# A change to a kernel

A Trainium2 kernel in Tile. Each change is traced through the code before it is run; then its result is given, and at the end why.

## The reference

~~~python
import numpy as np
import jax
import jax.numpy as jnp
def _softmax(x, axis=-1):
    return jax.nn.softmax(x, axis=axis)
def _gelu(x):
    return jax.nn.gelu(x, approximate=True)
def _silu(x):
    return jax.nn.silu(x)
def _sigmoid(x):
    return jax.nn.sigmoid(x)
def _layernorm(x, axis=-1, eps=1e-05):
    m = jnp.mean(x, axis=axis, keepdims=True)
    v = jnp.var(x, axis=axis, keepdims=True)
    return (x - m) / jnp.sqrt(v + eps)
def _scatter_add(tgt, idx, src, axis=0):
    return tgt.at[idx].add(src)
def _segment_sum(src, seg, n):
    return jax.ops.segment_sum(src, seg, n)
kernel_name = 'mk_flamingo_gated_d1_seqx_r8_c08aa6'
def setup_inputs(seed: int=0):
    np.random.seed(seed)
    _w = jnp.asarray
    def _rec_inputs():
        import jax
        import jax.numpy as jnp
        _rk = jax.random.key(seed)
        x = -0.000125 + 0.9999 * jax.random.normal(jax.random.fold_in(_rk, 1), (128, 64, 128), jnp.float32)
        _lenS = 64 - jax.random.randint(jax.random.fold_in(_rk, 7), (128,), 0, max(1, 64 // 4) + 1, jnp.int32)
        _lenS2 = 64 - jax.random.randint(jax.random.fold_in(_rk, 8), (128,), 0, max(1, 64 // 4) + 1, jnp.int32)
        _ctx_1024P = jax.random.normal(jax.random.fold_in(_rk, 11), (128, 16, 128), jnp.float32)
        _ctx_1024c = jax.random.dirichlet(jax.random.fold_in(_rk, 511), 0.3 * jnp.ones((16,), jnp.float32), (128, 64))
        _ctx_1024t = jnp.einsum('bsk,bkd->bsd', _ctx_1024c, _ctx_1024P)
        _ctx_1024t = _ctx_1024t * jax.lax.rsqrt(jnp.mean(jnp.square(_ctx_1024t)) + 1e-12) * 0.953939
        ctx_1024 = -1.52775e-05 + 0.999936 * (_ctx_1024t + 0.3 * jax.random.normal(jax.random.fold_in(_rk, 611), (128, 64, 128), jnp.float32))
        _g = jax.random.normal(jax.random.fold_in(_rk, 9001), (2, 1), jnp.float32)
        _g = jnp.sign(_g) * jnp.maximum(jnp.abs(_g), 1.0) + (_g == 0) * 1.0
        g_xattn = _g[0]
        g_ffn = _g[1]
        return (x, ctx_1024, g_xattn, g_ffn)
    x, ctx_1024, g_xattn, g_ffn = _rec_inputs()
    def _L0_xattn_setup():
        import jax, jax.numpy as jnp
        import numpy as np
        import math
        NHEADS = 16
        CAUSAL = True
        NEG_INF = -1e+18
        key = jax.random.key(seed)
        kq, kk, kv = jax.random.split(key, 3)
        B, S, D = (4, 1024, 128)
        q = jax.random.normal(kq, (B, S, D), dtype=jnp.float32)
        k = jax.random.normal(kk, (B, S, D), dtype=jnp.float32)
        v = jax.random.normal(kv, (B, S, D), dtype=jnp.float32)
        return {'q': q, 'k': k, 'v': v}
    _L0_xattn_all = _L0_xattn_setup()
    _L0_xattn_in = {k: v for k, v in _L0_xattn_all.items() if k in ()}
    del _L0_xattn_all
    def _L0_ffn_setup():
        import jax, jax.numpy as jnp
        import numpy as np
        D, H, E, K, S = (128, 256, 8, 2, 1)
        B, L = (4, 256)
        key = jax.random.key(seed)
        ks = jax.random.split(key, 9)
        std = 0.02
        return {'x': jax.random.normal(ks[0], (B, L, D), dtype=jnp.float32), 'router_w': jax.random.normal(ks[1], (E, D), dtype=jnp.float32) * std, 'experts_bias': jnp.zeros((E,), dtype=jnp.float32), 'w1': jax.random.normal(ks[2], (E, D, H), dtype=jnp.float32) * std, 'w3': jax.random.normal(ks[3], (E, D, H), dtype=jnp.float32) * std, 'w2': jax.random.normal(ks[4], (E, H, D), dtype=jnp.float32) * std, 'sw1': jax.random.normal(ks[5], (S, D, H), dtype=jnp.float32) * std, 'sw3': jax.random.normal(ks[6], (S, D, H), dtype=jnp.float32) * std, 'sw2': jax.random.normal(ks[7], (S, H, D), dtype=jnp.float32) * std}
    _L0_ffn_all = _L0_ffn_setup()
    _L0_ffn_in = {k: v for k, v in _L0_ffn_all.items() if k in ('router_w', 'experts_bias', 'w1', 'w3', 'w2', 'sw1', 'sw3', 'sw2')}
    del _L0_ffn_all
    return {'x': x, 'ctx_1024': ctx_1024, 'g_xattn': g_xattn, 'g_ffn': g_ffn, 'L0_ffn_router_w': _L0_ffn_in['router_w'], 'L0_ffn_experts_bias': _L0_ffn_in['experts_bias'], 'L0_ffn_w1': _L0_ffn_in['w1'], 'L0_ffn_w3': _L0_ffn_in['w3'], 'L0_ffn_w2': _L0_ffn_in['w2'], 'L0_ffn_sw1': _L0_ffn_in['sw1'], 'L0_ffn_sw3': _L0_ffn_in['sw3'], 'L0_ffn_sw2': _L0_ffn_in['sw2']}
def reference(x, ctx_1024, g_xattn, g_ffn, L0_ffn_router_w, L0_ffn_experts_bias, L0_ffn_w1, L0_ffn_w3, L0_ffn_w2, L0_ffn_sw1, L0_ffn_sw3, L0_ffn_sw2):
    import jax
    import jax.numpy as jnp
    def _L0_xattn_ref(q, k, v):
        import jax, jax.numpy as jnp
        import numpy as np
        import math
        NHEADS = 16
        CAUSAL = True
        NEG_INF = -1e+18
        B, S, D = q.shape
        hd = D // NHEADS
        qh = q.reshape(B, S, NHEADS, hd)
        kh = k.reshape(B, S, NHEADS, hd)
        vh = v.reshape(B, S, NHEADS, hd)
        scores = jnp.einsum('bsqd,bskd->bsqk', qh, kh) / math.sqrt(hd)
        if CAUSAL:
            mask = jnp.tril(jnp.ones((NHEADS, NHEADS), dtype=bool))
            scores = jnp.where(mask, scores, jnp.asarray(NEG_INF, scores.dtype))
        attn = jax.nn.softmax(scores, axis=-1)
        out = jnp.einsum('bsqk,bskd->bsqd', attn, vh)
        return out.reshape(B, S, D)
    def _L0_ffn_ref(x, router_w, experts_bias, w1, w3, w2, sw1, sw3, sw2):
        import jax, jax.numpy as jnp
        import numpy as np
        D, H, E, K, S = (128, 256, 8, 2, 1)
        B, L = (4, 256)
        b, l, d = x.shape
        xf = x.reshape(-1, d)
        sg = jnp.einsum('td,sdh->tsh', xf, sw1)
        su = jnp.einsum('td,sdh->tsh', xf, sw3)
        shared_out = jnp.einsum('tsh,shd->td', jax.nn.silu(sg) * su, sw2)
        logits = xf @ router_w.T + experts_bias
        rw, sel = jax.lax.top_k(logits, K)
        rw = jax.nn.softmax(rw.astype(jnp.float32), axis=-1).astype(x.dtype)
        cw = (jax.nn.one_hot(sel, E, dtype=x.dtype) * rw[..., None]).sum(axis=1)
        g = jnp.einsum('td,edh->teh', xf, w1)
        u = jnp.einsum('td,edh->teh', xf, w3)
        eo = jax.nn.silu(g) * u
        moe_out = jnp.einsum('te,teh,ehd->td', cw, eo, w2)
        return (moe_out + shared_out).reshape(b, l, d)
    x = x + jnp.tanh(g_xattn[0]) * _L0_xattn_ref(_layernorm(x, axis=-1), ctx_1024, ctx_1024)
    x = x + jnp.tanh(g_ffn[0]) * _L0_ffn_ref(_layernorm(x, axis=-1), L0_ffn_router_w, L0_ffn_experts_bias, L0_ffn_w1, L0_ffn_w3, L0_ffn_w2, L0_ffn_sw1, L0_ffn_sw3, L0_ffn_sw2)
    return x
_drawn_inputs = setup_inputs
def setup_inputs(seed=0):
    import zlib
    import numpy as np
    out = dict(_drawn_inputs(seed))
    spreads = {'L0_ffn_experts_bias': (0.0, 0.8)}
    factors = {'L0_ffn_router_w': 8.0,
     'L0_ffn_w1': 8.0,
     'L0_ffn_w3': 8.0,
     'L0_ffn_w2': 8.0,
     'L0_ffn_sw1': 8.0,
     'L0_ffn_sw3': 8.0,
     'L0_ffn_sw2': 8.0}
    for name, (base, spread) in spreads.items():
        noise = np.random.default_rng([zlib.crc32(name.encode()), seed]).standard_normal(out[name].shape)
        drawn = base * np.exp(spread * noise) if base else spread * noise
        out[name] = jnp.asarray(drawn.astype(out[name].dtype))
    for name, factor in factors.items():
        out[name] = (out[name] * factor).astype(out[name].dtype)
    return out
~~~

## The kernel

This version passes the check below.

~~~python
import math
from contextlib import ExitStack
import concourse.bass as bass
import concourse.tile as tile
from concourse import mybir
from concourse.masks import make_identity
from concourse._compat import with_exitstack
FP = mybir.dt.float32
AF = mybir.ActivationFunctionType
ALU = mybir.AluOpType
AX = mybir.AxisListType
PSUM = bass.MemoryType.PSUM
P = 128
D = 128
H = 256
E = 8
NH = 16
HD = D // NH
J = 4
G = P * J
QB = 4
NB = NH // QB
NKS = [QB * (b + 1) for b in range(NB)]
OFFS = [sum(QB * n for n in NKS[:b]) for b in range(NB)]
NS = sum(QB * n for n in NKS)
EPS = 1e-5
NEG_INF = -1e18
LOWEST = -3e38
@with_exitstack
def kernel_body(
    ctx: ExitStack,
    tc: tile.TileContext,
    x: bass.AP,
    ctx_in: bass.AP,
    g_xattn: bass.AP,
    g_ffn: bass.AP,
    router_w: bass.AP,
    experts_bias: bass.AP,
    w1: bass.AP,
    w3: bass.AP,
    w2: bass.AP,
    sw1: bass.AP,
    sw3: bass.AP,
    sw2: bass.AP,
    out: bass.AP,
):
    nc = tc.nc
    B, L, _ = x.shape
    NG = B * L // G
    xg = x.rearrange("b l d -> (b l) d").rearrange("(g p j) d -> g p j d", p=P, j=J)
    cg = ctx_in.rearrange("b l d -> (b l) d").rearrange("(g p j) d -> g p j d", p=P, j=J)
    og = out.rearrange("b l d -> (b l) d").rearrange("(g p j) d -> g p j d", p=P, j=J)
    const = ctx.enter_context(tc.tile_pool(name="const", bufs=1))
    io = ctx.enter_context(tc.tile_pool(name="io", bufs=3))
    att = ctx.enter_context(tc.tile_pool(name="att", bufs=2))
    big = ctx.enter_context(tc.tile_pool(name="big", bufs=2))
    small = ctx.enter_context(tc.tile_pool(name="small", bufs=3))
    ffn = ctx.enter_context(tc.tile_pool(name="ffn", bufs=3))
    ps_up = ctx.enter_context(tc.tile_pool(name="ps_up", bufs=2, space=PSUM))
    ps_dn = ctx.enter_context(tc.tile_pool(name="ps_dn", bufs=2, space=PSUM))
    ps_m = ctx.enter_context(tc.tile_pool(name="ps_m", bufs=2, space=PSUM))
    loaded = {}
    def load(g):
        xt = io.tile([P, J, D], FP, tag="xt", name=f"xt_{g}")
        ct = io.tile([P, J, D], FP, tag="ct", name=f"ct_{g}")
        nc.sync.dma_start(out=xt, in_=xg[g])
        nc.sync.dma_start(out=ct, in_=cg[g])
        loaded[g] = (xt, ct)
    load(0)
    rw = const.tile([E, D], FP, name="rw")
    nc.scalar.dma_start(out=rw, in_=router_w)
    gx = const.tile([P, 1], FP, name="gx")
    nc.scalar.dma_start(out=gx, in_=g_xattn.partition_broadcast(P))
    gf = const.tile([P, 1], FP, name="gf")
    nc.scalar.dma_start(out=gf, in_=g_ffn.partition_broadcast(P))
    eb = const.tile([P, E], FP, name="eb")
    nc.scalar.dma_start(out=eb, in_=experts_bias.partition_broadcast(P))
    w1s = const.tile([P, E + 1, H], FP, name="w1s")
    w3s = const.tile([P, E + 1, H], FP, name="w3s")
    w2s = const.tile([P, E + 1, H // P, D], FP, name="w2s")
    nc.scalar.dma_start(out=w1s[:, E, :], in_=sw1[0])
    nc.scalar.dma_start(out=w3s[:, E, :], in_=sw3[0])
    nc.scalar.dma_start(out=w2s[:, E], in_=sw2[0].rearrange("(c p) d -> p c d", p=P))
    for lo in range(0, E, 4):
        hi = lo + 4
        nc.scalar.dma_start(out=w1s[:, lo:hi, :], in_=w1[lo:hi].rearrange("e d h -> d e h"))
        nc.scalar.dma_start(out=w3s[:, lo:hi, :], in_=w3[lo:hi].rearrange("e d h -> d e h"))
        for e in range(lo, hi):
            nc.sync.dma_start(out=w2s[:, e], in_=w2[e].rearrange("(c p) d -> p c d", p=P))
    ident = const.tile([P, P], FP, name="ident")
    make_identity(nc, ident)
    mhalf = const.tile([P, J], FP, name="mhalf")
    nc.gpsimd.memset(mhalf, -0.5)
    rank = const.tile([P, E], FP, name="rank")
    for e in range(E):
        nc.gpsimd.memset(rank[:, e : e + 1], float(E - e))
    later = const.tile([P, QB, QB], FP, name="later")
    later_f = later.rearrange("p q k -> p (q k)")
    nc.gpsimd.memset(later_f, 0.0)
    nc.gpsimd.affine_select(
        out=later_f,
        in_=later_f,
        pattern=[[1, QB], [-1, QB]],
        compare_op=ALU.is_ge,
        fill=NEG_INF,
        base=0,
        channel_multiplier=0,
    )
    later_b = later.unsqueeze(1).to_broadcast([P, J, QB, QB])
    tgx = const.tile([P, 1], FP, name="tgx")
    nc.scalar.activation(tgx, gx, AF.Tanh)
    tgf = const.tile([P, 1], FP, name="tgf")
    nc.scalar.activation(tgf, gf, AF.Tanh)
    rwT = const.tile([P, E], FP, name="rwT")
    rwp = ps_m.tile([P, E], FP, tag="psm", name="rwp")
    nc.tensor.transpose(rwp, rw, ident[:E, :E])
    nc.vector.tensor_copy(rwT, rwp)
    rank_b = rank.unsqueeze(1).to_broadcast([P, J, E])
    eb_b = eb.unsqueeze(1).to_broadcast([P, J, E])
    def layernorm(dst, src, g, which):
        st = small.tile([P, J, 6], FP, tag=f"st{which}", name=f"st{which}_{g}")
        mv = small.tile([P, J, 2], FP, tag=f"mv{which}", name=f"mv{which}_{g}")
        for j in range(J):
            nc.vector.bn_stats(st[:, j, :], src[:, j, :])
        for j in range(J):
            nc.vector.bn_aggr(mv[:, j, :], st[:, j, :])
        ve = small.tile([P, J], FP, tag=f"ve{which}", name=f"ve{which}_{g}")
        nc.vector.tensor_scalar(ve, mv[:, :, 1], EPS, None, ALU.add)
        rs = small.tile([P, J], FP, tag=f"rs{which}", name=f"rs{which}_{g}")
        nc.gpsimd.tensor_tensor(rs, ve, mhalf, ALU.pow)
        for j in range(J):
            nc.vector.tensor_scalar(
                dst[:, j, :], src[:, j, :], mv[:, j, 0:1], rs[:, j : j + 1],
                ALU.subtract, ALU.mult,
            )
    ready = {}
    def prepare(g):
        xt, ct = loaded.pop(g)
        if g + 1 < NG:
            load(g + 1)
        q = att.tile([P, J, D], FP, tag="q", name=f"q_{g}")
        layernorm(q, xt, g, "a")
        vT = att.tile([P, J, HD, NH], FP, tag="vT", name=f"vT_{g}")
        nc.scalar.copy(vT, ct.rearrange("p j (k d) -> p j d k", d=HD))
        yield
        pr = big.tile([P, J, NS * HD], FP, tag="pr", name=f"pr_{g}")
        for j in range(J):
            for b, nk in enumerate(NKS):
                nc.vector.tensor_tensor(
                    pr[:, j, OFFS[b] * HD : (OFFS[b] + QB * nk) * HD].rearrange(
                        "p (q k d) -> p q k d", q=QB, d=HD
                    ),
                    q[:, j, b * QB * HD : (b + 1) * QB * HD]
                    .rearrange("p (q d) -> p q d", d=HD)
                    .unsqueeze(2)
                    .to_broadcast([P, QB, nk, HD]),
                    ct[:, j, : nk * HD]
                    .rearrange("p (k d) -> p k d", d=HD)
                    .unsqueeze(1)
                    .to_broadcast([P, QB, nk, HD]),
                    ALU.mult,
                )
            yield
        s = att.tile([P, J, NS], FP, tag="s", name=f"s_{g}")
        nc.vector.tensor_reduce(
            s.rearrange("p j n -> p (j n)"),
            pr.rearrange("p j (n d) -> p (j n) d", d=HD),
            AX.X,
            ALU.add,
        )
        yield
        def rows(t, b):
            return t[:, :, OFFS[b] : OFFS[b] + QB * NKS[b]].rearrange(
                "p j (q k) -> p j q k", q=QB
            )
        for b, nk in enumerate(NKS):
            diag = rows(s, b)[:, :, :, nk - QB : nk]
            nc.gpsimd.tensor_tensor(diag, diag, later_b, ALU.add)
        mx = small.tile([P, J, NH], FP, tag="mx", name=f"mx_{g}")
        for b, nk in enumerate(NKS):
            nc.vector.tensor_reduce(mx[:, :, b * QB : (b + 1) * QB], rows(s, b), AX.X, ALU.max)
        for b, nk in enumerate(NKS):
            nc.vector.tensor_tensor(
                rows(s, b),
                rows(s, b),
                mx[:, :, b * QB : (b + 1) * QB].unsqueeze(3).to_broadcast([P, J, QB, nk]),
                ALU.subtract,
            )
        pe = att.tile([P, J, NS], FP, tag="pe", name=f"pe_{g}")
        nc.scalar.activation(pe, s, AF.Exp, scale=1.0 / math.sqrt(HD))
        yield
        den = small.tile([P, J, NH], FP, tag="den", name=f"den_{g}")
        for b, nk in enumerate(NKS):
            nc.vector.tensor_reduce(den[:, :, b * QB : (b + 1) * QB], rows(pe, b), AX.X, ALU.add)
        rd = small.tile([P, J, NH], FP, tag="rd", name=f"rd_{g}")
        nc.vector.reciprocal(rd, den)
        nc.vector.tensor_scalar(rd, rd, tgx, None, ALU.mult)
        o = att.tile([P, J, D], FP, tag="o", name=f"o_{g}")
        pv = big.tile([P, J * NS * HD], FP, tag="pr", name=f"pv_{g}")
        for b, nk in enumerate(NKS):
            n = QB * HD * nk
            base = J * OFFS[b] * HD
            for j in range(J):
                nc.vector.tensor_tensor(
                    pv[:, base + j * n : base + (j + 1) * n].rearrange(
                        "p (q d k) -> p q d k", q=QB, d=HD
                    ),
                    pe[:, j, OFFS[b] : OFFS[b] + QB * nk]
                    .rearrange("p (q k) -> p q k", q=QB)
                    .unsqueeze(2)
                    .to_broadcast([P, QB, HD, nk]),
                    vT[:, j, :, :nk].unsqueeze(1).to_broadcast([P, QB, HD, nk]),
                    ALU.mult,
                )
            nc.vector.tensor_reduce(
                o[:, :, b * QB * HD : (b + 1) * QB * HD],
                pv[:, base : base + J * n].rearrange("p (j m k) -> p j m k", j=J, k=nk),
                AX.X,
                ALU.add,
            )
            yield
        o16 = o.rearrange("p j (h d) -> p (j h) d", d=HD)
        nc.vector.tensor_tensor(
            o16,
            o16,
            rd.rearrange("p j h -> p (j h)").unsqueeze(2).to_broadcast([P, J * NH, HD]),
            ALU.mult,
        )
        x1 = io.tile([P, J, D], FP, tag="x1", name=f"x1_{g}")
        nc.gpsimd.tensor_tensor(x1, o, xt, ALU.add)
        yield
        xn = att.tile([P, J, D], FP, tag="xn", name=f"xn_{g}")
        layernorm(xn, x1, g, "b")
        tp = ps_m.tile([P, J, P], FP, tag="psm", name=f"tp_{g}")
        for j in range(J):
            nc.tensor.transpose(tp[:, j, :], xn[:, j, :], ident)
        xT = att.tile([P, J, P], FP, tag="xT", name=f"xT_{g}")
        nc.scalar.copy(xT, tp)
        yield
        lp = ps_m.tile([P, J, E], FP, tag="psm", name=f"lp_{g}")
        for j in range(J):
            nc.tensor.matmul(lp[:, j, :], xT[:, j, :], rwT, start=True, stop=True)
        def r8(name):
            return small.tile([P, J, E], FP, tag=name, name=f"{name}_{g}")
        def r1(name):
            return small.tile([P, J], FP, tag=name, name=f"{name}_{g}")
        def wide(t):
            return t.unsqueeze(2).to_broadcast([P, J, E])
        lg = r8("lg")
        nc.vector.tensor_tensor(lg, lp, eb_b, ALU.add)
        def best(src, n):
            m, eq, r, sel = r1(f"m{n}"), r8(f"eq{n}"), r1(f"r{n}"), r8(f"sel{n}")
            nc.vector.tensor_reduce(m, src, AX.X, ALU.max)
            nc.vector.tensor_tensor(eq, src, wide(m), ALU.is_equal)
            nc.vector.tensor_tensor(eq, eq, rank_b, ALU.mult)
            nc.vector.tensor_reduce(r, eq, AX.X, ALU.max)
            nc.vector.tensor_tensor(sel, wide(r), rank_b, ALU.is_equal)
            return m, sel
        m1, sel1 = best(lg, 1)
        lg2 = r8("lg2")
        nc.vector.scalar_tensor_tensor(lg2, sel1, LOWEST, lg, ALU.mult, ALU.add)
        m2, sel2 = best(lg2, 2)
        df, ex, w_1, w_2 = r1("df"), r1("ex"), r1("w_1"), r1("w_2")
        nc.vector.tensor_tensor(df, m2, m1, ALU.subtract)
        nc.scalar.activation(ex, df, AF.Exp)
        nc.vector.tensor_scalar(w_1, ex, 1.0, None, ALU.add)
        nc.vector.reciprocal(w_1, w_1)
        nc.vector.tensor_scalar(w_1, w_1, tgf, None, ALU.mult)
        nc.vector.tensor_tensor(w_2, w_1, ex, ALU.mult)
        cw = r8("cw")
        nc.vector.tensor_tensor(sel1, sel1, wide(w_1), ALU.mult)
        nc.vector.tensor_tensor(sel2, sel2, wide(w_2), ALU.mult)
        nc.vector.tensor_tensor(cw, sel1, sel2, ALU.add)
        ready[g] = (x1, xT, cw)
        yield
    def up(g, e):
        x1, xT, cw = ready[g]
        rhs = xT.rearrange("p j t -> p (j t)")
        h = ffn.tile([P, H // P, G], FP, tag="h", name=f"h_{g}_{e}")
        for c in range(H // P):
            gp = ps_up.tile([P, G], FP, tag="gp", name=f"gp_{g}_{e}_{c}")
            nc.tensor.matmul(gp, w1s[:, e, c * P : (c + 1) * P], rhs, start=True, stop=True)
            upp = ps_up.tile([P, G], FP, tag="upp", name=f"up_{g}_{e}_{c}")
            nc.tensor.matmul(upp, w3s[:, e, c * P : (c + 1) * P], rhs, start=True, stop=True)
            sg = ffn.tile([P, G], FP, tag="sg", name=f"sg_{g}_{e}_{c}")
            nc.scalar.activation(sg, gp, AF.Silu)
            nc.vector.tensor_tensor(h[:, c, :], sg, upp, ALU.mult)
        return h
    acc = {}
    def down(g, e, h):
        x1, xT, cw = ready[g]
        op = ps_dn.tile([P, J, D], FP, tag="op", name=f"op_{g}_{e}")
        for j in range(J):
            for c in range(H // P):
                nc.tensor.matmul(
                    op[:, j, :],
                    h[:, c, j * P : (j + 1) * P],
                    w2s[:, e, c, :],
                    start=(c == 0),
                    stop=(c == H // P - 1),
                )
        if e == E:
            acc[g] = io.tile([P, J, D], FP, tag="acc", name=f"acc_{g}")
            nc.vector.scalar_tensor_tensor(acc[g], op, tgf, x1, ALU.mult, ALU.add)
            return
        for j in range(J):
            nc.vector.scalar_tensor_tensor(
                acc[g][:, j, :], op[:, j, :], cw[:, j, e : e + 1], acc[g][:, j, :],
                ALU.mult, ALU.add,
            )
        if e == E - 1:
            nc.sync.dma_start(out=og[g], in_=acc.pop(g))
    order = [E, *range(E)]
    for _ in prepare(0):
        pass
    pending = None
    for g in range(NG):
        parts = prepare(g + 1) if g + 1 < NG else iter(())
        for e in order:
            h = up(g, e)
            if pending is not None:
                down(*pending)
            pending = (g, e, h)
            for _ in range(2):
                next(parts, None)
        for _ in parts:
            pass
    down(*pending)
_INS = [
    "x", "ctx_1024", "g_xattn", "g_ffn", "L0_ffn_router_w", "L0_ffn_experts_bias",
    "L0_ffn_w1", "L0_ffn_w3", "L0_ffn_w2", "L0_ffn_sw1", "L0_ffn_sw3", "L0_ffn_sw2",
]
_OUTS = [((128, 64, 128), "float32")]
def kernel(**inputs):
    import numpy as _np
    import concourse.bacc as _bacc
    import concourse.tile as _tile
    from concourse import mybir as _mybir
    from concourse.bass_utils import run_bass_kernel_spmd as _run
    nc = _bacc.Bacc("TRN2", target_bir_lowering=False, num_devices=1)
    arrays, args = {}, []
    for name in _INS:
        a = _np.ascontiguousarray(inputs[name])
        arrays[f"in_{name}_dram"] = a
        args.append(
            nc.dram_tensor(
                f"in_{name}_dram", a.shape, _mybir.dt.from_np(a.dtype), kind="ExternalInput"
            ).ap()
        )
    for i, (shape, dtype) in enumerate(_OUTS):
        dt = _mybir.dt.from_np(_np.dtype(dtype))
        args.append(nc.dram_tensor(f"out_{i}_dram", shape, dt, kind="ExternalOutput").ap())
    with _tile.TileContext(nc) as tc:
        kernel_body(tc, *args)
    r = _run(nc, [arrays], core_ids=[0])
    got = tuple(r.results[0][f"out_{i}_dram"] for i in range(len(_OUTS)))
    return got[0]
~~~

## The check

Each version is built for the chip and then run in the instruction-level simulator with its race detector on. The run must end, and the outputs must be finite and agree with the reference within bounds. A version can fail by a data race, a semaphore race, a deadlock, NaN or inf, wrong values, a read of memory that it has not written, or a refusal by the build. The simulator fills memory that was never written with NaN and refuses most reads of bytes that still belong to an earlier tile. Tile gives a tile its slot at its first write; tiles of one tag take their slots in the order in which the code first writes them, while other ready work may be reordered; a deadlock over slots is found when the kernel is built.

## Change 1, to the kernel above

~~~diff
--- before.py
+++ after.py
@@ -6,18 +6,22 @@
 from concourse.masks import make_identity
 from concourse._compat import with_exitstack
 FP = mybir.dt.float32
+I32 = mybir.dt.int32
 AF = mybir.ActivationFunctionType
 ALU = mybir.AluOpType
 AX = mybir.AxisListType
 PSUM = bass.MemoryType.PSUM
+DRAM = bass.MemoryType.DRAM
 P = 128
 D = 128
 H = 256
 E = 8
+K = 2
 NH = 16
 HD = D // NH
 J = 4
 G = P * J
+KJ = K * J
 QB = 4
 NB = NH // QB
 NKS = [QB * (b + 1) for b in range(NB)]
@@ -26,6 +30,8 @@
 EPS = 1e-5
 NEG_INF = -1e18
 LOWEST = -3e38
+STAGES = [5, 4, 4, 3]
+WW = 2 * H + (H // P) * D
 @with_exitstack
 def kernel_body(
     ctx: ExitStack,
@@ -47,15 +53,19 @@
     nc = tc.nc
     B, L, _ = x.shape
     NG = B * L // G
+    assert sum(STAGES) == NG
     xg = x.rearrange("b l d -> (b l) d").rearrange("(g p j) d -> g p j d", p=P, j=J)
     cg = ctx_in.rearrange("b l d -> (b l) d").rearrange("(g p j) d -> g p j d", p=P, j=J)
     og = out.rearrange("b l d -> (b l) d").rearrange("(g p j) d -> g p j d", p=P, j=J)
     const = ctx.enter_context(tc.tile_pool(name="const", bufs=1))
+    dram = ctx.enter_context(tc.tile_pool(name="dram", bufs=1, space=DRAM))
     io = ctx.enter_context(tc.tile_pool(name="io", bufs=3))
     att = ctx.enter_context(tc.tile_pool(name="att", bufs=2))
     big = ctx.enter_context(tc.tile_pool(name="big", bufs=2))
     small = ctx.enter_context(tc.tile_pool(name="small", bufs=3))
-    ffn = ctx.enter_context(tc.tile_pool(name="ffn", bufs=3))
+    ffn = ctx.enter_context(tc.tile_pool(name="ffn", bufs=2))
+    wts = ctx.enter_context(tc.tile_pool(name="wts", bufs=3))
+    plans = ctx.enter_context(tc.tile_pool(name="plans", bufs=1))
     ps_up = ctx.enter_context(tc.tile_pool(name="ps_up", bufs=2, space=PSUM))
     ps_dn = ctx.enter_context(tc.tile_pool(name="ps_dn", bufs=2, space=PSUM))
     ps_m = ctx.enter_context(tc.tile_pool(name="ps_m", bufs=2, space=PSUM))
@@ -75,22 +85,31 @@
     nc.scalar.dma_start(out=gf, in_=g_ffn.partition_broadcast(P))
     eb = const.tile([P, E], FP, name="eb")
     nc.scalar.dma_start(out=eb, in_=experts_bias.partition_broadcast(P))
-    w1s = const.tile([P, E + 1, H], FP, name="w1s")
-    w3s = const.tile([P, E + 1, H], FP, name="w3s")
-    w2s = const.tile([P, E + 1, H // P, D], FP, name="w2s")
-    nc.scalar.dma_start(out=w1s[:, E, :], in_=sw1[0])
-    nc.scalar.dma_start(out=w3s[:, E, :], in_=sw3[0])
-    nc.scalar.dma_start(out=w2s[:, E], in_=sw2[0].rearrange("(c p) d -> p c d", p=P))
-    for lo in range(0, E, 4):
-        hi = lo + 4
-        nc.scalar.dma_start(out=w1s[:, lo:hi, :], in_=w1[lo:hi].rearrange("e d h -> d e h"))
-        nc.scalar.dma_start(out=w3s[:, lo:hi, :], in_=w3[lo:hi].rearrange("e d h -> d e h"))
-        for e in range(lo, hi):
-            nc.sync.dma_start(out=w2s[:, e], in_=w2[e].rearrange("(c p) d -> p c d", p=P))
+    w1s = const.tile([P, H], FP, name="w1s")
+    w3s = const.tile([P, H], FP, name="w3s")
+    w2s = const.tile([P, H // P, D], FP, name="w2s")
+    nc.scalar.dma_start(out=w1s, in_=sw1[0])
+    nc.scalar.dma_start(out=w3s, in_=sw3[0])
+    nc.scalar.dma_start(out=w2s, in_=sw2[0].rearrange("(c p) d -> p c d", p=P))
+    wall = dram.tile([E, P, WW], FP, name="wall")
+    nc.scalar.dma_start(out=wall[:, :, 0:H], in_=w1)
+    nc.scalar.dma_start(out=wall[:, :, H : 2 * H], in_=w3)
+    for c in range(H // P):
+        nc.scalar.dma_start(
+            out=wall[:, :, 2 * H + c * D : 2 * H + (c + 1) * D], in_=w2[:, c * P : (c + 1) * P, :]
+        )
     ident = const.tile([P, P], FP, name="ident")
     make_identity(nc, ident)
     mhalf = const.tile([P, J], FP, name="mhalf")
     nc.gpsimd.memset(mhalf, -0.5)
+    ones = const.tile([P, P], FP, name="ones")
+    nc.gpsimd.memset(ones, 1.0)
+    before = const.tile([P, P], FP, name="before")
+    nc.gpsimd.memset(before, 1.0)
+    nc.gpsimd.affine_select(
+        out=before, in_=before, pattern=[[1, P]], compare_op=ALU.is_gt, fill=0.0,
+        base=0, channel_multiplier=-1,
+    )
     rank = const.tile([P, E], FP, name="rank")
     for e in range(E):
         nc.gpsimd.memset(rank[:, e : e + 1], float(E - e))
@@ -107,6 +126,9 @@
         channel_multiplier=0,
     )
     later_b = later.unsqueeze(1).to_broadcast([P, J, QB, QB])
+    chain = const.tile([P, E, KJ + 1], FP, name="chain")
+    nc.gpsimd.memset(chain, 1.0)
+    nc.gpsimd.memset(chain[:, :, 0:1], 0.0)
     tgx = const.tile([P, 1], FP, name="tgx")
     nc.scalar.activation(tgx, gx, AF.Tanh)
     tgf = const.tile([P, 1], FP, name="tgf")
@@ -117,6 +139,47 @@
     nc.vector.tensor_copy(rwT, rwp)
     rank_b = rank.unsqueeze(1).to_broadcast([P, J, E])
     eb_b = eb.unsqueeze(1).to_broadcast([P, J, E])
+    base = const.tile([P, NG, J, D], FP, name="base")
+    mm = const.tile([P, NG, E, KJ + 1], FP, name="mm")
+    wt12 = const.tile([P, NG, K, J], FP, name="wt12")
+    slot_in = const.tile([P, NG, KJ], I32, name="slot_in")
+    slot_f = const.tile([P, NG, KJ], FP, name="slot_f")
+    slot_out = const.tile([P, NG, KJ], I32, name="slot_out")
+    stage_of, first, groups = {}, [], []
+    for s, n in enumerate(STAGES):
+        first.append(len(stage_of))
+        groups.append(list(range(len(stage_of), len(stage_of) + n)))
+        for g in groups[s]:
+            stage_of[g] = s
+    CAP = [n * G for n in STAGES]
+    NBK = [2 * n * G // P + E - 1 for n in STAGES]
+    NBK = [n + n % 2 for n in NBK]
+    REG = [c + P for c in CAP]
+    xs = [dram.tile([E * REG[s], D], FP, name=f"xs{s}") for s in range(len(STAGES))]
+    ys = [dram.tile([NBK[s] * P, D], FP, name=f"ys{s}") for s in range(len(STAGES))]
+    MMAX = max(CAP) // P
+    NBMAX = max(NBK)
+    iota_i = const.tile([P, max(NBMAX, MMAX)], I32, name="iota_i")
+    nc.gpsimd.iota(iota_i, pattern=[[1, max(NBMAX, MMAX)]], base=0, channel_multiplier=0)
+    bidx = const.tile([P, NBMAX], FP, name="bidx")
+    nc.vector.tensor_scalar(bidx, iota_i[:, :NBMAX], 1.0, None, ALU.add)
+    full = const.tile([P, MMAX], FP, name="full")
+    nc.vector.tensor_scalar(full, iota_i[:, :MMAX], float(P), None, ALU.mult)
+    eidx = const.tile([P, E], FP, name="eidx")
+    nc.vector.tensor_scalar(eidx, rank, -1.0, float(E), ALU.mult, ALU.add)
+    eoff = {}
+    for reg in sorted(set(REG)):
+        eoff[reg] = const.tile([P, E], FP, name=f"eoff{reg}")
+        nc.vector.tensor_scalar(eoff[reg], eidx, float(reg), float(P), ALU.mult, ALU.add)
+    zeros = const.tile([P, D], FP, name="zeros")
+    nc.gpsimd.memset(zeros, 0.0)
+    puts = {}
+    for s in range(len(STAGES)):
+        puts[s] = []
+        for e in range(E):
+            put = nc.sync.dma_start(out=xs[s][e * REG[s] : e * REG[s] + P, :], in_=zeros)
+            puts[s].append(put.ins)
+            tc.add_to_no_dep_group(f"put{s}", put.ins)
     def layernorm(dst, src, g, which):
         st = small.tile([P, J, 6], FP, tag=f"st{which}", name=f"st{which}_{g}")
         mv = small.tile([P, J, 2], FP, tag=f"mv{which}", name=f"mv{which}_{g}")
@@ -133,8 +196,8 @@
                 dst[:, j, :], src[:, j, :], mv[:, j, 0:1], rs[:, j : j + 1],
                 ALU.subtract, ALU.mult,
             )
-    ready = {}
     def prepare(g):
+        s = stage_of[g]
         xt, ct = loaded.pop(g)
         if g + 1 < NG:
             load(g + 1)
@@ -161,9 +224,9 @@
                     ALU.mult,
                 )
             yield
-        s = att.tile([P, J, NS], FP, tag="s", name=f"s_{g}")
+        sc = att.tile([P, J, NS], FP, tag="s", name=f"s_{g}")
         nc.vector.tensor_reduce(
-            s.rearrange("p j n -> p (j n)"),
+            sc.rearrange("p j n -> p (j n)"),
             pr.rearrange("p j (n d) -> p (j n) d", d=HD),
             AX.X,
             ALU.add,
@@ -174,20 +237,20 @@
                 "p j (q k) -> p j q k", q=QB
             )
         for b, nk in enumerate(NKS):
-            diag = rows(s, b)[:, :, :, nk - QB : nk]
+            diag = rows(sc, b)[:, :, :, nk - QB : nk]
             nc.gpsimd.tensor_tensor(diag, diag, later_b, ALU.add)
         mx = small.tile([P, J, NH], FP, tag="mx", name=f"mx_{g}")
         for b, nk in enumerate(NKS):
-            nc.vector.tensor_reduce(mx[:, :, b * QB : (b + 1) * QB], rows(s, b), AX.X, ALU.max)
+            nc.vector.tensor_reduce(mx[:, :, b * QB : (b + 1) * QB], rows(sc, b), AX.X, ALU.max)
         for b, nk in enumerate(NKS):
             nc.vector.tensor_tensor(
-                rows(s, b),
-                rows(s, b),
+                rows(sc, b),
+                rows(sc, b),
                 mx[:, :, b * QB : (b + 1) * QB].unsqueeze(3).to_broadcast([P, J, QB, nk]),
                 ALU.subtract,
             )
         pe = att.tile([P, J, NS], FP, tag="pe", name=f"pe_{g}")
-        nc.scalar.activation(pe, s, AF.Exp, scale=1.0 / math.sqrt(HD))
+        nc.scalar.activation(pe, sc, AF.Exp, scale=1.0 / math.sqrt(HD))
         yield
         den = small.tile([P, J, NH], FP, tag="den", name=f"den_{g}")
         for b, nk in enumerate(NKS):
@@ -199,10 +262,10 @@
         pv = big.tile([P, J * NS * HD], FP, tag="pr", name=f"pv_{g}")
         for b, nk in enumerate(NKS):
             n = QB * HD * nk
-            base = J * OFFS[b] * HD
+            at = J * OFFS[b] * HD
             for j in range(J):
                 nc.vector.tensor_tensor(
-                    pv[:, base + j * n : base + (j + 1) * n].rearrange(
+                    pv[:, at + j * n : at + (j + 1) * n].rearrange(
                         "p (q d k) -> p q d k", q=QB, d=HD
                     ),
                     pe[:, j, OFFS[b] : OFFS[b] + QB * nk]
@@ -214,7 +277,7 @@
                 )
             nc.vector.tensor_reduce(
                 o[:, :, b * QB * HD : (b + 1) * QB * HD],
-                pv[:, base : base + J * n].rearrange("p (j m k) -> p j m k", j=J, k=nk),
+                pv[:, at : at + J * n].rearrange("p (j m k) -> p j m k", j=J, k=nk),
                 AX.X,
                 ALU.add,
             )
@@ -229,7 +292,7 @@
         x1 = io.tile([P, J, D], FP, tag="x1", name=f"x1_{g}")
         nc.gpsimd.tensor_tensor(x1, o, xt, ALU.add)
         yield
-        xn = att.tile([P, J, D], FP, tag="xn", name=f"xn_{g}")
+        xn = io.tile([P, J, D], FP, tag="xn", name=f"xn_{g}")
         layernorm(xn, x1, g, "b")
         tp = ps_m.tile([P, J, P], FP, tag="psm", name=f"tp_{g}")
         for j in range(J):
@@ -248,84 +311,252 @@
             return t.unsqueeze(2).to_broadcast([P, J, E])
         lg = r8("lg")
         nc.vector.tensor_tensor(lg, lp, eb_b, ALU.add)
-        def best(src, n):
-            m, eq, r, sel = r1(f"m{n}"), r8(f"eq{n}"), r1(f"r{n}"), r8(f"sel{n}")
+        hot = mm[:, g, :, 1:]
+        def best(src, k):
+            m, eq, r = r1(f"m{k}"), r8(f"eq{k}"), r1(f"r{k}")
+            sel = hot[:, :, k * J : (k + 1) * J].rearrange("p e j -> p j e")
             nc.vector.tensor_reduce(m, src, AX.X, ALU.max)
             nc.vector.tensor_tensor(eq, src, wide(m), ALU.is_equal)
             nc.vector.tensor_tensor(eq, eq, rank_b, ALU.mult)
             nc.vector.tensor_reduce(r, eq, AX.X, ALU.max)
             nc.vector.tensor_tensor(sel, wide(r), rank_b, ALU.is_equal)
             return m, sel
-        m1, sel1 = best(lg, 1)
+        m1, sel1 = best(lg, 0)
         lg2 = r8("lg2")
         nc.vector.scalar_tensor_tensor(lg2, sel1, LOWEST, lg, ALU.mult, ALU.add)
-        m2, sel2 = best(lg2, 2)
-        df, ex, w_1, w_2 = r1("df"), r1("ex"), r1("w_1"), r1("w_2")
+        m2, sel2 = best(lg2, 1)
+        yield
+        cs = small.tile([P, E, KJ + 1], FP, tag="cs", name=f"cs_{g}")
+        if g == first[s]:
+            nc.gpsimd.memset(mm[:, g, :, 0:1], 0.0)
+        nc.vector.tensor_tensor_scan(
+            cs.rearrange("p e i -> p (e i)"),
+            chain.rearrange("p e i -> p (e i)"),
+            mm[:, g].rearrange("p e i -> p (e i)"),
+            0.0,
+            ALU.mult,
+            ALU.add,
+        )
+        if g != groups[s][-1]:
+            nc.vector.tensor_copy(mm[:, g + 1, :, 0:1], cs[:, :, KJ : KJ + 1])
+        else:
+            counted[s] = cs
+        pos = ps_m.tile([P, E, KJ], FP, tag="psm", name=f"pos_{g}")
+        nc.tensor.matmul(pos, before, hot, start=True, stop=False)
+        nc.tensor.matmul(pos, ones, cs[:, :, 0:KJ], start=False, stop=True)
+        at = small.tile([P, KJ, E], FP, tag="at", name=f"at_{g}")
+        nc.vector.tensor_tensor(
+            at,
+            pos.rearrange("p e i -> p i e"),
+            eoff[REG[s]].unsqueeze(1).to_broadcast([P, KJ, E]),
+            ALU.add,
+        )
+        nc.vector.tensor_tensor(at, at, hot.rearrange("p e i -> p i e"), ALU.mult)
+        nc.vector.tensor_reduce(slot_f[:, g, :], at, AX.X, ALU.add)
+        nc.vector.tensor_copy(slot_in[:, g, :], slot_f[:, g, :])
+        for k in range(K):
+            for j in range(J):
+                i = k * J + j
+                put = nc.gpsimd.indirect_dma_start(
+                    out=xs[s][:, :],
+                    out_offset=bass.IndirectOffsetOnAxis(ap=slot_in[:, g, i : i + 1], axis=0),
+                    in_=xn[:, j, :],
+                    in_offset=None,
+                )
+                tc.declare_no_dep(put.ins, group=f"put{s}", reason="disjoint rows")
+                tc.add_to_no_dep_group(f"put{s}", put.ins)
+                puts[s].append(put.ins)
+        yield
+        df, ex, w_1 = r1("df"), r1("ex"), r1("w_1")
         nc.vector.tensor_tensor(df, m2, m1, ALU.subtract)
         nc.scalar.activation(ex, df, AF.Exp)
         nc.vector.tensor_scalar(w_1, ex, 1.0, None, ALU.add)
         nc.vector.reciprocal(w_1, w_1)
-        nc.vector.tensor_scalar(w_1, w_1, tgf, None, ALU.mult)
-        nc.vector.tensor_tensor(w_2, w_1, ex, ALU.mult)
-        cw = r8("cw")
-        nc.vector.tensor_tensor(sel1, sel1, wide(w_1), ALU.mult)
-        nc.vector.tensor_tensor(sel2, sel2, wide(w_2), ALU.mult)
-        nc.vector.tensor_tensor(cw, sel1, sel2, ALU.add)
-        ready[g] = (x1, xT, cw)
-        yield
-    def up(g, e):
-        x1, xT, cw = ready[g]
+        nc.vector.tensor_scalar(wt12[:, g, 0, :], w_1, tgf, None, ALU.mult)
+        nc.vector.tensor_tensor(wt12[:, g, 1, :], wt12[:, g, 0, :], ex, ALU.mult)
+        yield
         rhs = xT.rearrange("p j t -> p (j t)")
-        h = ffn.tile([P, H // P, G], FP, tag="h", name=f"h_{g}_{e}")
+        h = ffn.tile([P, H // P, G], FP, tag="hs", name=f"hs_{g}")
         for c in range(H // P):
-            gp = ps_up.tile([P, G], FP, tag="gp", name=f"gp_{g}_{e}_{c}")
-            nc.tensor.matmul(gp, w1s[:, e, c * P : (c + 1) * P], rhs, start=True, stop=True)
-            upp = ps_up.tile([P, G], FP, tag="upp", name=f"up_{g}_{e}_{c}")
-            nc.tensor.matmul(upp, w3s[:, e, c * P : (c + 1) * P], rhs, start=True, stop=True)
-            sg = ffn.tile([P, G], FP, tag="sg", name=f"sg_{g}_{e}_{c}")
+            gp = ps_up.tile([P, G], FP, tag="gp", name=f"gp_{g}_{c}")
+            nc.tensor.matmul(gp, w1s[:, c * P : (c + 1) * P], rhs, start=True, stop=True)
+            up = ps_up.tile([P, G], FP, tag="up", name=f"up_{g}_{c}")
+            nc.tensor.matmul(up, w3s[:, c * P : (c + 1) * P], rhs, start=True, stop=True)
+            sg = ffn.tile([P, G], FP, tag="sg", name=f"sg_{g}_{c}")
             nc.scalar.activation(sg, gp, AF.Silu)
-            nc.vector.tensor_tensor(h[:, c, :], sg, upp, ALU.mult)
-        return h
-    acc = {}
-    def down(g, e, h):
-        x1, xT, cw = ready[g]
-        op = ps_dn.tile([P, J, D], FP, tag="op", name=f"op_{g}_{e}")
+            nc.vector.tensor_tensor(h[:, c, :], sg, up, ALU.mult)
+        yield
+        op = ps_dn.tile([P, J, D], FP, tag="op", name=f"op_{g}")
         for j in range(J):
             for c in range(H // P):
                 nc.tensor.matmul(
                     op[:, j, :],
                     h[:, c, j * P : (j + 1) * P],
-                    w2s[:, e, c, :],
+                    w2s[:, c, :],
                     start=(c == 0),
                     stop=(c == H // P - 1),
                 )
-        if e == E:
-            acc[g] = io.tile([P, J, D], FP, tag="acc", name=f"acc_{g}")
-            nc.vector.scalar_tensor_tensor(acc[g], op, tgf, x1, ALU.mult, ALU.add)
-            return
-        for j in range(J):
-            nc.vector.scalar_tensor_tensor(
-                acc[g][:, j, :], op[:, j, :], cw[:, j, e : e + 1], acc[g][:, j, :],
-                ALU.mult, ALU.add,
-            )
-        if e == E - 1:
-            nc.sync.dma_start(out=og[g], in_=acc.pop(g))
-    order = [E, *range(E)]
-    for _ in prepare(0):
-        pass
-    pending = None
-    for g in range(NG):
-        parts = prepare(g + 1) if g + 1 < NG else iter(())
-        for e in order:
-            h = up(g, e)
-            if pending is not None:
-                down(*pending)
-            pending = (g, e, h)
-            for _ in range(2):
-                next(parts, None)
-        for _ in parts:
+        nc.vector.scalar_tensor_tensor(base[:, g], op, tgf, x1, ALU.mult, ALU.add)
+        yield
+    counted, table = {}, {}
+    def plan(s):
+        cap, reg, nb = CAP[s], REG[s], NBK[s]
+        cp = ps_m.tile([P, E], FP, tag="psm", name=f"cp_{s}")
+        nc.tensor.matmul(cp, ones, counted[s][:, :, KJ], start=True, stop=True)
+        cnt = plans.tile([P, E], FP, tag="cnt", name=f"cnt_{s}")
+        nc.scalar.copy(cnt, cp)
+        m = cap // P
+        over = plans.tile([P, E, MMAX], FP, tag="over", name=f"over_{s}")[:, :, :m]
+        nc.vector.tensor_tensor(
+            over,
+            cnt.unsqueeze(2).to_broadcast([P, E, m]),
+            full[:, :m].unsqueeze(1).to_broadcast([P, E, m]),
+            ALU.is_gt,
+        )
+        nbe = plans.tile([P, E], FP, tag="nbe", name=f"nbe_{s}")
+        nc.vector.tensor_reduce(nbe, over, AX.X, ALU.add)
+        cum = plans.tile([P, E], FP, tag="cum", name=f"cum_{s}")
+        nc.vector.tensor_tensor_scan(cum, ones[:, :E], nbe, 0.0, ALU.mult, ALU.add)
+        v = plans.tile([P, E], FP, tag="v", name=f"v_{s}")
+        nc.vector.scalar_tensor_tensor(v, cum, -float(P), cnt, ALU.mult, ALU.add)
+        dl = plans.tile([P, E], FP, tag="dl", name=f"dl_{s}")
+        nc.vector.tensor_scalar(dl, v, -1.0, None, ALU.mult)
+        nc.vector.tensor_tensor(dl, dl, eoff[reg], ALU.subtract)
+        nc.vector.tensor_tensor(v, v, eoff[reg], ALU.add)
+        dv = plans.tile([P, E - 1], FP, tag="dv", name=f"dv_{s}")
+        nc.vector.tensor_tensor(dv, v[:, 1:], v[:, : E - 1], ALU.subtract)
+        bb = plans.tile([P, NBMAX], FP, tag="bb", name=f"bb_{s}")[:, :nb]
+        nc.vector.tensor_scalar(bb, bidx[:, :nb], cum[:, E - 1 : E], -1.0, ALU.min, ALU.add)
+        ge = plans.tile([P, NBMAX, E - 1], FP, tag="ge", name=f"ge_{s}")[:, :nb]
+        nc.vector.tensor_tensor(
+            ge,
+            bb.unsqueeze(2).to_broadcast([P, nb, E - 1]),
+            cum[:, : E - 1].unsqueeze(1).to_broadcast([P, nb, E - 1]),
+            ALU.is_ge,
+        )
+        tab = plans.tile([P, 2, NBMAX], I32, tag="tab", name=f"tab_{s}")
+        be = plans.tile([P, NBMAX], FP, tag="be", name=f"be_{s}")[:, :nb]
+        nc.vector.tensor_reduce(be, ge, AX.X, ALU.add)
+        nc.vector.tensor_copy(tab[:, 1, :nb], be)
+        nc.vector.tensor_tensor(ge, ge, dv.unsqueeze(1).to_broadcast([P, nb, E - 1]), ALU.mult)
+        bs = plans.tile([P, NBMAX], FP, tag="bs", name=f"bs_{s}")[:, :nb]
+        nc.vector.tensor_reduce(bs, ge, AX.X, ALU.add)
+        nc.vector.scalar_tensor_tensor(bs, bb, float(P), bs, ALU.mult, ALU.add)
+        nc.vector.tensor_scalar(tab[:, 0, :nb], bs, v[:, 0:1], None, ALU.add)
+        table[s] = tab
+        n, g0 = STAGES[s], first[s]
+        sh = plans.tile([P, max(STAGES), KJ, E], FP, tag="sh", name=f"sh_{s}")[:, :n]
+        for g in groups[s]:
+            nc.vector.tensor_tensor(
+                sh[:, g - g0],
+                mm[:, g, :, 1:].rearrange("p e i -> p i e"),
+                dl.unsqueeze(1).to_broadcast([P, KJ, E]),
+                ALU.mult,
+            )
+        sr = plans.tile([P, max(STAGES), KJ], FP, tag="sr", name=f"sr_{s}")[:, :n]
+        nc.vector.tensor_reduce(sr, sh, AX.X, ALU.add)
+        nc.vector.tensor_tensor(
+            slot_out[:, g0 : g0 + n, :], sr, slot_f[:, g0 : g0 + n, :], ALU.add
+        )
+    def block_pair(s, b):
+        xb = wts.tile([P, 2, D], FP, tag="xb", name=f"xb_{s}_{b}")
+        wb = wts.tile([P, 2, WW], FP, tag="wb", name=f"wb_{s}_{b}")
+        tab = table[s]
+        for i in range(2):
+            row = nc.sync.value_load(
+                tab[0:1, 0, b + i : b + i + 1], min_val=0, max_val=E * REG[s] - P
+            )
+            e = nc.sync.value_load(tab[0:1, 1, b + i : b + i + 1], min_val=0, max_val=E - 1)
+            got = nc.sync.dma_start(out=xb[:, i, :], in_=xs[s][bass.ds(row, P), :])
+            for put in puts[s]:
+                tc.add_manual_dep(
+                    got.ins, put.name,
+                    mybir.DependencyInfo(mybir.DependencyClass.Sync, mybir.DependencyReason.DATA),
+                    reason="dispatched rows",
+                )
+            nc.sync.dma_start(
+                out=wb[:, i, :], in_=wall[bass.ds(e, 1), :, :].rearrange("o p w -> (o p) w")
+            )
+        tp = ps_m.tile([P, 2, P], FP, tag="psm", name=f"tb_{s}_{b}")
+        for i in range(2):
+            nc.tensor.transpose(tp[:, i, :], xb[:, i, :], ident)
+        xbT = ffn.tile([P, 2, P], FP, tag="xbT", name=f"xbT_{s}_{b}")
+        nc.scalar.copy(xbT, tp)
+        yield
+        gp = ps_up.tile([P, 2, H // P, P], FP, tag="gp", name=f"gb_{s}_{b}")
+        up = ps_up.tile([P, 2, H // P, P], FP, tag="up", name=f"ub_{s}_{b}")
+        for o, at in ((gp, 0), (up, H)):
+            for i in range(2):
+                for c in range(H // P):
+                    nc.tensor.matmul(
+                        o[:, i, c, :],
+                        wb[:, i, at + c * P : at + (c + 1) * P],
+                        xbT[:, i, :],
+                        start=True,
+                        stop=True,
+                    )
+        sg = ffn.tile([P, 2, H // P, P], FP, tag="sg", name=f"sb_{s}_{b}")
+        nc.scalar.activation(sg, gp, AF.Silu)
+        h = ffn.tile([P, 2, H // P, P], FP, tag="hb", name=f"hb_{s}_{b}")
+        nc.vector.tensor_tensor(h, sg, up, ALU.mult)
+        yield
+        op = ps_dn.tile([P, 2, D], FP, tag="op", name=f"ob_{s}_{b}")
+        for i in range(2):
+            for c in range(H // P):
+                nc.tensor.matmul(
+                    op[:, i, :],
+                    h[:, i, c, :],
+                    wb[:, i, 2 * H + c * D : 2 * H + (c + 1) * D],
+                    start=(c == 0),
+                    stop=(c == H // P - 1),
+                )
+        yb = ffn.tile([P, 2, D], FP, tag="yb", name=f"yb_{s}_{b}")
+        nc.scalar.copy(yb, op)
+        nc.scalar.dma_start(
+            out=ys[s][b * P : (b + 2) * P, :].rearrange("(i p) d -> p i d", p=P), in_=yb
+        )
+        yield
+    def combine(g):
+        s = stage_of[g]
+        yg = ffn.tile([P, KJ, D], FP, tag="yg", name=f"yg_{g}")
+        for i in range(KJ):
+            nc.gpsimd.indirect_dma_start(
+                out=yg[:, i, :],
+                out_offset=None,
+                in_=ys[s][:, :],
+                in_offset=bass.IndirectOffsetOnAxis(ap=slot_out[:, g, i : i + 1], axis=0),
+            )
+        acc = base[:, g]
+        for j in range(J):
+            for k in range(K):
+                nc.vector.scalar_tensor_tensor(
+                    acc[:, j, :], yg[:, k * J + j, :], wt12[:, g, k, j : j + 1], acc[:, j, :],
+                    ALU.mult, ALU.add,
+                )
+        nc.sync.dma_start(out=og[g], in_=acc)
+        yield
+    def routed(s):
+        plan(s)
+        yield
+        for b in range(0, NBK[s], 2):
+            yield from block_pair(s, b)
+        for g in groups[s]:
+            yield from combine(g)
+    PARTS = 15
+    for s in range(len(STAGES) + 1):
+        fg = [p for g in (groups[s] if s < len(STAGES) else []) for p in [g]]
+        bg = routed(s - 1) if s > 0 else iter(())
+        nbg = (1 + 3 * NBK[s - 1] // 2 + STAGES[s - 1]) if s > 0 else 0
+        total = max(1, PARTS * len(fg))
+        done = want = 0.0
+        for g in fg:
+            for _ in prepare(g):
+                want += nbg / total
+                while done < want:
+                    done += 1
+                    next(bg, None)
+        for _ in bg:
             pass
-    down(*pending)
 _INS = [
     "x", "ctx_1024", "g_xattn", "g_ffn", "L0_ffn_router_w", "L0_ffn_experts_bias",
     "L0_ffn_w1", "L0_ffn_w3", "L0_ffn_w2", "L0_ffn_sw1", "L0_ffn_sw3", "L0_ffn_sw2",
~~~

### Trace

1. The diff, in order.
   - Constants: adds `I32`, `DRAM`, `K=2`, `KJ=8`, `STAGES=[5,4,4,3]` (sum 16, equal to NG) and `WW=768`.
   - Pools: `dram`, `wts` (3) and `plans` (1) are new. `ffn` drops to 2.
   - Weights: only the shared expert stays in SBUF. Expert weights go to the DRAM tile `wall`.
   - Constant tiles: `ones`, `before`, `chain`, `base`, `mm`, `wt12`, the slot tables, `iota_i`, `bidx`, `full`, `eidx`, `eoff`, `zeros`. DRAM tiles `xs`, `ys` per stage.
   - Zero rows are put into `xs`.
   - `prepare`: renames, `xn` moves to `io`, one-hots go to `mm`. It adds the scan, position matmuls, scatter, weights and shared expert.
   - New: `plan`, `block_pair`, `combine`, `routed` and the driver loop.

2. Renames. `s` becomes the stage and scores become `sc`; every score use is changed, including `rows(sc, b)` and `activation(pe, sc...)`. The integer `base` becomes `at`, later rebound to a tile after its last integer use. `counted` and `table` are assigned before any generator runs.

3. SBUF bytes per partition.
   - const is about 46,128: `base` 32,768, `mm` 4,608, shared weights 3,072, slots 1,536, and the rest near 4,100.
   - io is 3*8,192 = 24,576.
   - att is 2*13,312 = 26,624.
   - big is 2*20,480 = 40,960.
   - small is about 3*2,256 = 6,768.
   - ffn is 2*(4,096+2,048+1,024+2,048+1,024+4,096) = 28,672.
   - wts is 3*(1,024+6,144) = 21,504.
   - plans is about 4,572.
   - The total is about 199,800, or 195 KiB. The Trainium skill's SBUF page gives about 208 KiB usable on trn2, so it fits with 13 KiB to spare.
   - PSUM: `gp` and `up` take 4 banks, `op` 2, `psm` 2, in all 8. `gb`, with 2*2*128 fp32, is exactly one bank.

4. Do slots collide? `before` keeps 1 where f - p > 0, so the `before` matmul sums hot over partitions below m. In the scan, index 0 has chain 0, so the state becomes the carry in `mm[..., 0]`. Index i adds hot[i-1], so `cs[:, :, 0:KJ]` is exclusive and `cs[KJ]` inclusive. The `ones` matmul sums it over all partitions. `pos` is therefore a unique rank per expert, across partitions, i and groups. The second matmul uses `start=False` on the same columns, so it accumulates. All integers are small and exact.

5. Who writes the carry? For g = 0, 5, 9, 13 the memset does. For g = 1, `tensor_copy(mm[:, g + 1, :, 0:1], ...)` in `prepare(0)` writes it before `prepare(1)` is traced. For g = 4, `counted[0] = cs`. `first[s]` is appended before the stage's groups, giving 0, 5, 9, 13. The columns of `hot` are written by `best(…,0)` and `best(…,1)`, columns 0..3 and 4..7.

6. Bounds of the scatter. The row is e*REG + 128 + pos. Each token meets an expert at most once, so pos < CAP. For stage 0, REG = 2560+128 = 2688, so the largest row is 7*2688+128+2559 = 21503, the last of 21504. The zero puts cover e*REG..e*REG+127. Scatter rows start at e*REG+128, so zero puts and scatters are disjoint. Dropping their mutual order by `declare_no_dep` does no harm to the bytes. Within one DMA the indices are unique too, as the DMA page demands.

7. Does a block read unwritten rows? `over` counts m with cnt > 128m, so nbe = ceil(cnt/128). v = cnt - 128*cum + e*REG + 128. Take cnt = 300, e = 0, cum = 3: v = 44, and starts are 44, 172, 300. Block 0 reads 44..171: 84 zero rows and 44 token rows. The last reads 300..427, and tokens end at 128+299 = 427. The lowest possible start is e*REG+1. For cnt = 2560 the start is 7*REG+2560 = E*REG-128, the `max_val`. No unwritten row is read.

8. Block to expert. `bb = min(b+1, cum[7]) - 1` clamps padding blocks to the last real block. `be` counts cum[0..6] <= bb, skipping empty experts. `ge * dv` telescopes v[be]-v[0]; adding 128*bb and v[0] gives the start. `be` is reduced before `ge` is overwritten. The block count bound is sum of ceilings <= 8n+7, with NBK = 8n+8 after evening: 48, 40, 40, 32. Each b, including clamped ones, writes its own rows of `ys`, so `ys` is fully written.

9. Is the return row right? `dl` is formed from `v` before `eoff` is added to `v`, hence dl = -(cnt - 128*cum) - eoff. The row is slot_f + dl = pos - cnt + 128*cum. In the example, pos 0 gives 84, and in block 0 row 128 of `xs` is at 128-44 = 84. They match. Experts in `sh` are selected by the one-hot.

10. Is the dynamic read of `xs` ordered after the writes? `routed(s)` starts only after all `prepare` of stage s is exhausted, so `puts[s]` holds 8 zero puts and 8n scatters (48 for stage 0). `got` receives a `Sync` manual edge to each. The recorded name is the put's, the reader being the instruction object passed first, so the reader is the one that waits. `ys`, `wall`, `tab` and `slot_out` carry no exemption and have ordinary tracked dependencies. Could the detector treat a scatter as touching all of `xs`? The Trainium skill does not say; the real rows are disjoint, so this remains a residual risk.

11. Weights and layout. `wall[e, p, 512 + c*128 + d]` holds w2[e, c*128+p, d], which is what `wb[:, i, 2 * H + c * D ...]` needs against `h[:, i, c, :]`. `ys` is written as "(i p) d -> p i d" on the DRAM side, with i = block within the pair. The DMA rule against stepping partitions in later dims concerns the SBUF side, and `yb` is plain. All up-projection groups in a bank are single start/stop matmuls. In `op`, group i=1 opens after i=0 has finished both c, so cleared has_written bits destroy nothing.

12. Slots and deadlock. A `psm` tile is always drained before its part yields, so two rotating slots suffice. `xbT`, `hb` and `hs` cross one yield and have 2 buffers, each used by one sequential stream. `counted[s]` is read by `plan(s)`, traced after the first part of the next group. With 3 `cs` buffers its slot is not needed then. `plans` has one slot per tag, and `plan(s+1)` follows every reader from stage s in trace order. `tab` is read by value loads on sync behind earlier `load` DMAs. Those loads wait on slots of already traced work only, so no cycle appears.

13. Engine legality. Pool touches no PSUM: the memsets, iota, selects and indirect DMAs are in SBUF or DRAM. Each vector instruction has at most one PSUM input (`pos`, `up`, `op`, `lp`, each with an SBUF partner, and `rwp`, alone in a `tensor_copy`). Plain DMAs do not cast, and int conversions happen in `tensor_copy` or vector outputs of exact integers. Two-input operands all start at partition 0.

14. Arithmetic of the combine. `wt12[...,0]` = tgf/(1+ex) and `wt12[...,1]` = that times ex, the top-2 softmax. `yg` index k*J+j matches slot index i. `base[:, g]` starts as tgf*shared + x1, written in `prepare`'s last part, and is read only in a later stage. Stage 4 has no foreground and drains `routed(3)`, so groups 13..15 are stored.

15. Weighing. No certain fault was found. The riskiest access is the dynamic read of `xs` rows beside exempted scatters. It is closed by the `for put in puts[s]` manual edges for order, and by `eoff` plus unique `pos` for disjointness. What remains is how conservatively the race detector sees unordered scatters, and builder details of the new calls. The forecast is that the version passes.

Verdict before the run: it passes the check (chance of passing: 77 in 100).

### Result

The version passed the check. It also gave the right result on a Trainium2 chip.

## Why change 1 passed

A near version produced NaN or inf:

~~~text
NonfiniteError: xs0_156 has 8448 nan elements, 51.5625%
~~~

From that version to this one (the hunks that bear on the fault; 2 others are left out):

~~~diff
--- before.py
+++ after.py
@@ -155,5 +155,6 @@
     NBK = [2 * n * G // P + E - 1 for n in STAGES]
     NBK = [n + n % 2 for n in NBK]
-    xs = [dram.tile([E * CAP[s] + NBK[s] * P, D], FP, name=f"xs{s}") for s in range(len(STAGES))]
+    REG = [c + P for c in CAP]
+    xs = [dram.tile([E * REG[s], D], FP, name=f"xs{s}") for s in range(len(STAGES))]
     ys = [dram.tile([NBK[s] * P, D], FP, name=f"ys{s}") for s in range(len(STAGES))]
     MMAX = max(CAP) // P
@@ -162,5 +163,5 @@
     nc.gpsimd.iota(iota_i, pattern=[[1, max(NBMAX, MMAX)]], base=0, channel_multiplier=0)
     bidx = const.tile([P, NBMAX], FP, name="bidx")
-    nc.vector.tensor_copy(bidx, iota_i[:, :NBMAX])
+    nc.vector.tensor_scalar(bidx, iota_i[:, :NBMAX], 1.0, None, ALU.add)
     full = const.tile([P, MMAX], FP, name="full")
     nc.vector.tensor_scalar(full, iota_i[:, :MMAX], float(P), None, ALU.mult)
@@ -168,7 +169,16 @@
     nc.vector.tensor_scalar(eidx, rank, -1.0, float(E), ALU.mult, ALU.add)
     eoff = {}
-    for cap in sorted(set(CAP)):
-        eoff[cap] = const.tile([P, E], FP, name=f"eoff{cap}")
-        nc.vector.tensor_scalar(eoff[cap], eidx, float(cap), None, ALU.mult)
+    for reg in sorted(set(REG)):
+        eoff[reg] = const.tile([P, E], FP, name=f"eoff{reg}")
+        nc.vector.tensor_scalar(eoff[reg], eidx, float(reg), float(P), ALU.mult, ALU.add)
+    zeros = const.tile([P, D], FP, name="zeros")
+    nc.gpsimd.memset(zeros, 0.0)
+    puts = {}
+    for s in range(len(STAGES)):
+        puts[s] = []
+        for e in range(E):
+            put = nc.sync.dma_start(out=xs[s][e * REG[s] : e * REG[s] + P, :], in_=zeros)
+            puts[s].append(put.ins)
+            tc.add_to_no_dep_group(f"put{s}", put.ins)
     def layernorm(dst, src, g, which):
         st = small.tile([P, J, 6], FP, tag=f"st{which}", name=f"st{which}_{g}")
@@ -339,5 +349,5 @@
             at,
             pos.rearrange("p e i -> p i e"),
-            eoff[CAP[s]].unsqueeze(1).to_broadcast([P, KJ, E]),
+            eoff[REG[s]].unsqueeze(1).to_broadcast([P, KJ, E]),
             ALU.add,
         )
@@ -408,24 +418,31 @@
         cum = plans.tile([P, E], FP, tag="cum", name=f"cum_{s}")
         nc.vector.tensor_tensor_scan(cum, ones[:, :E], nbe, 0.0, ALU.mult, ALU.add)
-        ge = plans.tile([P, NBMAX, E], FP, tag="ge", name=f"ge_{s}")[:, :nb]
-        cum_b = cum.unsqueeze(1).to_broadcast([P, nb, E])
+        v = plans.tile([P, E], FP, tag="v", name=f"v_{s}")
+        nc.vector.scalar_tensor_tensor(v, cum, -float(P), cnt, ALU.mult, ALU.add)
+        dl = plans.tile([P, E], FP, tag="dl", name=f"dl_{s}")
+        nc.vector.tensor_scalar(dl, v, -1.0, None, ALU.mult)
+        nc.vector.tensor_tensor(dl, dl, eoff[reg], ALU.subtract)
+        nc.vector.tensor_tensor(v, v, eoff[reg], ALU.add)
+        dv = plans.tile([P, E - 1], FP, tag="dv", name=f"dv_{s}")
+        nc.vector.tensor_tensor(dv, v[:, 1:], v[:, : E - 1], ALU.subtract)
+        bb = plans.tile([P, NBMAX], FP, tag="bb", name=f"bb_{s}")[:, :nb]
+        nc.vector.tensor_scalar(bb, bidx[:, :nb], cum[:, E - 1 : E], -1.0, ALU.min, ALU.add)
+        ge = plans.tile([P, NBMAX, E - 1], FP, tag="ge", name=f"ge_{s}")[:, :nb]
         nc.vector.tensor_tensor(
-            ge, bidx[:, :nb].unsqueeze(2).to_broadcast([P, nb, E]), cum_b, ALU.is_ge
-        )
+            ge,
+            bb.unsqueeze(2).to_broadcast([P, nb, E - 1]),
+            cum[:, : E - 1].unsqueeze(1).to_broadcast([P, nb, E - 1]),
+            ALU.is_ge,
+        )
+        tab = plans.tile([P, 2, NBMAX], I32, tag="tab", name=f"tab_{s}")
         be = plans.tile([P, NBMAX], FP, tag="be", name=f"be_{s}")[:, :nb]
         nc.vector.tensor_reduce(be, ge, AX.X, ALU.add)
-        nc.vector.tensor_tensor(ge, ge, cum_b, ALU.mult)
+        nc.vector.tensor_copy(tab[:, 1, :nb], be)
+        nc.vector.tensor_tensor(ge, ge, dv.unsqueeze(1).to_broadcast([P, nb, E - 1]), ALU.mult)
         bs = plans.tile([P, NBMAX], FP, tag="bs", name=f"bs_{s}")[:, :nb]
-        nc.vector.tensor_reduce(bs, ge, AX.X, ALU.max)
-        nc.vector.tensor_tensor(bs, bidx[:, :nb], bs, ALU.subtract)
-        nc.vector.tensor_scalar(bs, bs, float(P), None, ALU.mult)
-        tab = plans.tile([P, 2, NBMAX], I32, tag="tab", name=f"tab_{s}")
-        nc.vector.scalar_tensor_tensor(tab[:, 0, :nb], be, float(cap), bs, ALU.mult, ALU.add)
-        nc.vector.tensor_scalar(tab[:, 1, :nb], be, float(E - 1), None, ALU.min)
+        nc.vector.tensor_reduce(bs, ge, AX.X, ALU.add)
+        nc.vector.scalar_tensor_tensor(bs, bb, float(P), bs, ALU.mult, ALU.add)
+        nc.vector.tensor_scalar(tab[:, 0, :nb], bs, v[:, 0:1], None, ALU.add)
         table[s] = tab
-        dl = plans.tile([P, E], FP, tag="dl", name=f"dl_{s}")
-        nc.vector.tensor_tensor(dl, cum, nbe, ALU.subtract)
-        nc.vector.tensor_scalar(dl, dl, float(P), None, ALU.mult)
-        nc.vector.tensor_tensor(dl, dl, eoff[cap], ALU.subtract)
         n, g0 = STAGES[s], first[s]
         sh = plans.tile([P, max(STAGES), KJ, E], FP, tag="sh", name=f"sh_{s}")[:, :n]
@@ -448,5 +465,5 @@
         for i in range(2):
             row = nc.sync.value_load(
-                tab[0:1, 0, b + i : b + i + 1], min_val=0, max_val=E * CAP[s] + (NBK[s] - 1) * P
+                tab[0:1, 0, b + i : b + i + 1], min_val=0, max_val=E * REG[s] - P
             )
             e = nc.sync.value_load(tab[0:1, 1, b + i : b + i + 1], min_val=0, max_val=E - 1)
~~~

Each block reads 128 whole rows of `xs`, but an expert's token count is rarely a multiple of 128. The change packs tokens from `e*REG + 128` upward and lets its blocks end exactly at the last token. `v` is `cnt - 128*cum + e*REG + 128`, so the last block starts at `e*REG + cnt`. A short first block reaches down only into the rows that `puts` fill with `zeros`. Padding blocks are clamped by `bb` to the last real block, so they too read written rows.

The near version started blocks at `be*cap` plus whole multiples of `P` and had no zero rows. A partial last block then ran past the count, and padding blocks beyond the last real one read further rows that no scatter had written. The simulator fills such memory with NaN. The message fits one block read: 8448 elements are 66 rows of 128, out of 16384. The other 62 rows were written, so it is a partial last block; a padding block, which starts at or above `E*cap`, would be NaN in all 128 rows. Which expert's block it was is not printed.

Order is kept separately: `got` has a `Sync` edge to each entry of `puts[s]`, including the zero writes. The scatters are exempted from each other, but `pos` gives them distinct rows starting above the zero rows. The rule on unwritten memory comes from the check's description; the block arithmetic comes from the code.

The trace in hindsight. Step 7 decided it: it ran a count of 300 through the starts 44, 172 and 300 and found every row written. Step 8 covered the padding blocks. Recounted: 199,804 bytes of SBUF, 48 puts in stage 0, largest row 21503, `NBK` 48, 40, 40, 32. The result settles step 10's open doubt: the race detector accepted the exempted scatters. It also settles step 15's doubt about the new builder calls. The chip result was reported separately as right. No step rested on left-out lines.

To carry over. Where a kernel dispatches variable counts of rows into a scratch buffer and reads it back in fixed blocks, work out the first and last row of a partial block and of a padding block, and name the write that covers each.
